# A change to a kernel

A Trainium2 kernel in raw Bass. Each change is traced through the code before it is run; then its result is given, and at the end why.

## The inputs

From the reference program:

~~~python
kernel_name = 'mk_prb_d2_jaxref_r8_cc28c2'
~~~

The reference program's inputs, by name, type and shape:

~~~text
L0_attn_x: float32 [4, 256, 256]
L0_attn_in_proj_w: float32 [1160, 256]
L0_attn_conv_w: float32 [640, 4]
L0_attn_conv_b: float32 [640]
L0_attn_dt_bias: float32 [8]
L0_attn_A_log: float32 [8]
L0_attn_D: float32 [8]
L0_attn_norm_w: float32 [512]
L0_attn_out_proj_w: float32 [256, 512]
L0_ffn_ln1_w: float32 [256]
L0_ffn_wq: float32 [256, 2048]
L0_ffn_wk: float32 [256, 512]
L0_ffn_wv: float32 [256, 512]
L0_ffn_wo: float32 [2048, 256]
L0_ffn_ln2_w: float32 [256]
L0_ffn_gate_w: float32 [256, 8]
L0_ffn_w1: float32 [8, 256, 1024]
L0_ffn_w2: float32 [8, 1024, 256]
L0_ffn_w3: float32 [8, 256, 1024]
L1_attn_in_proj_w: float32 [256, 1344]
L1_attn_conv_w: float32 [768, 4]
L1_attn_conv_b: float32 [768]
L1_attn_A_log: float32 [64]
L1_attn_D: float32 [64]
L1_attn_dt_bias: float32 [64]
L1_attn_norm_w: float32 [512]
L1_attn_out_proj_w: float32 [512, 256]
L1_ffn_gate_w: float32 [16, 256]
L1_ffn_w_gate: float32 [16, 176, 256]
L1_ffn_w_up: float32 [16, 176, 256]
L1_ffn_w_down: float32 [16, 256, 176]
~~~

## The kernel

This version passes the check below. Parts that the changes do not touch are left out, as marked.

~~~python
from contextlib import ExitStack
import numpy as np
import concourse.bass as bass
from concourse import mybir
from concourse.alu_op_type import AluOpType as ALU
F32 = mybir.dt.float32
F32R = mybir.dt.float32r
BF16 = mybir.dt.bfloat16
ACT = mybir.ActivationFunctionType
X = mybir.AxisListType.X
P = 128
B, S, H = 4, 256, 256
T = B * S
KH = H // P
HALF = 512
NHALF = T // HALF
TT = T // P
# ... lines 18 to 21 left out
NHQ, NKV, D = 32, 8, 64
QT = NHQ * D // P
KT = NKV * D // P
X0, F0, TOP0 = 8, 1024, 2
# ... lines 26 to 33 left out
def half(hf):
    return slice(hf * HALF, (hf + 1) * HALF)
# ... lines 36 to 40 left out
def wait_after(eng, sem, n):
    if not (isinstance(n, int) and n <= 0):
        eng.wait_ge(sem, n)
def product3(nc, out, w_hi, w_lo, x_hi, x_lo, start, stop):
    nc.tensor.matmul(out, w_hi, x_hi, start=start, stop=False)
    nc.tensor.matmul(out, w_hi, x_lo, start=False, stop=False)
    return nc.tensor.matmul(out, w_lo, x_hi, start=False, stop=stop)
def norm_phase(nc, new, name, src, dst, ones, eps, centred, weight=None, hi=None, lo=None, ready=None):
    n = src.shape[1]
    width = n * P
    with ExitStack() as ctx:
        sb, sem = new(ctx)
# ... lines 53 to 144 left out
def mixer_project(nc, new, name, w_dram, cw_dram, xn_hi, xn_lo, conv_outs, gate_s, dt, cp, dt_rows, tiles, mup, dcol, bias_col, da_dram,
# ... lines 146 to 149 left out
    with ExitStack() as ctx:
        sb, sem = new(ctx)
# ... lines 152 to 248 left out
def turn_phase(nc, new, name, conv_x, bt, dt, cp, DT, x_tok, b_tok, dt_tok, cp_tok, ident):
    n, nh = bt.shape[0], DT.stop - DT.start
    with ExitStack() as ctx:
        sb, sem = new(ctx)
# ... lines 253 to 284 left out
def scan0_phase(nc, new, conv_x, bt, ct, x_tok, b_tok, dt_tok, cp_tok, da_dram, delta_dram, d_col, gate_s, y_t, ident):
    with ExitStack() as ctx:
        sb, sem = new(ctx)
# ... lines 288 to 298 left out
        through = sb("through", [P, NH0, P0])
# ... lines 300 to 303 left out
        ps_o = ctx.enter_context(nc.psum_tensor("s0_o", [P, HALF], F32))
        ps_t = ctx.enter_context(nc.psum_tensor("s0_t", [P, 2, HALF], F32))
# ... lines 306 to 363 left out
        def _(dve):
            dve.wait_ge(ld_delta, 16)
            for b, first, last in turns(dve, B):
                for c in range(2):
# ... lines 368 to 375 left out
                    nc.vector.tensor_tensor(m[:, c], decay[:, c], ps_g[:, c, 0:Q0].unsqueeze(1).to_broadcast([P, NH0, Q0]),
                                            ALU.mult).then_inc(m_made, 1)
                    if c == 0:
                        dve.wait_ge(xd_made, 2 * b + 1)
                        nc.vector.tensor_tensor(xdec[:], xd[:, 0], decay[:, 0, :, Q0 - 1:Q0].to_broadcast([P, NH0, P0]),
                                                ALU.mult).then_inc(xdec_made, 1)
                dve.wait_ge(o_made, b + 1)
                nc.vector.tensor_tensor(through[:], ps_o[:].rearrange("p (h q) -> p h q", q=P0),
                                        cp_tok[:, bass.ds(2 * b + 1, 1), :].rearrange("p a h -> p (a h)").unsqueeze(2).to_broadcast([P, NH0, P0]),
                                        ALU.mult).then_inc(o_scaled, 1)
# ... lines 386 to 388 left out
                nc.vector.tensor_tensor(y_tok[:, 1], ps_y[:, 1], through[:].rearrange("p h q -> p (h q)"), ALU.add).then_inc(y_kept, 1)
# ... lines 390 to 396 left out
def router_phase(nc, new, name, h_t, gw, lower, w_dram, ident, X_, TOP, renorm):
    with ExitStack() as ctx:
        sb, sem = new(ctx)
# ... lines 400 to 408 left out
        ps_t = ctx.enter_context(nc.psum_tensor(name + "_ps_t", [P, NHALF, HALF], F32))
        logits, shifted, exped, weighed, turned, copied, sent, chain = (
            sem(s) for s in ("logits", "shifted", "exped", "weighed", "turned", "copied", "sent", "chain"))
# ... lines 412 to 424 left out
        def _(act):
# ... lines 426 to 428 left out
            nc.scalar.activation(w_t[:].rearrange("e (a t) -> e a t", a=NHALF), ps_t[0:X_], ACT.Copy).then_inc(copied, 1)
# ... lines 430 to 435 left out
        def _(dve):
# ... lines 437 to 446 left out
            nc.vector.tensor_tensor(d[:], l3, mx[:].unsqueeze(2).to_broadcast(wide), ALU.subtract).then_inc(shifted, 1)
# ... lines 448 to 464 left out
def split_phase(nc, new, src, hi, lo):
    with ExitStack() as ctx:
        sb, sem = new(ctx)
        his = sem("his")
        block = ctx.enter_context(nc.Block())
        @block.scalar
        def _(act):
            for hf in range(NHALF):
                nc.scalar.activation(hi[:, :, half(hf)], src[:, :, half(hf)], ACT.Copy).then_inc(his, 1)
# ... lines 474 to 478 left out
def mixer_out_phase(nc, new, name, y_t, w_dram, addends, dst):
    n = y_t.shape[1]
    with ExitStack() as ctx:
        sb, sem = new(ctx)
# ... lines 483 to 488 left out
        loaded, w_his, y_his, w_los, y_los, made, chain = (
            sem(s) for s in ("loaded", "w_his", "y_his", "w_los", "y_los", "made", "chain"))
# ... lines 491 to 495 left out
        def _(act):
            for hf in range(NHALF):
                nc.scalar.activation(y_hi[:, :, half(hf)], y_t[:, :, half(hf)], ACT.Copy).then_inc(y_his, 1)
                if hf == 0:
                    act.wait_ge(loaded, 16)
                    nc.scalar.activation(w_hi[:], w_raw[:], ACT.Copy).then_inc(w_his, 1)
        @block.gpsimd
        def _(pool):
            pool.wait_ge(w_his, 1)
            nc.gpsimd.tensor_tensor(w_lo[:], w_raw[:], w_hi[:].bitcast(F32), ALU.subtract).then_inc(w_los, 1)
# ... lines 506 to 517 left out
        def _(dve):
            for hf in range(NHALF):
                dve.wait_ge(y_his, hf + 1)
                nc.vector.tensor_tensor(y_lo[:, :, half(hf)], y_t[:, :, half(hf)], y_hi[:, :, half(hf)].bitcast(F32),
                                        ALU.subtract).then_inc(y_los, 1)
            done = 0
            for hf in range(NHALF):
                for m in range(KH):
                    dve.wait_ge(made, hf * KH + m + 1)
                    for i, a in enumerate(addends):
                        src = ps[:, m, hf] if i == 0 else dst[:, m, half(hf)]
                        nc.vector.tensor_tensor(dst[:, m, half(hf)], src, a[:, m, half(hf)], ALU.add).then_inc(chain, 1)
                        done += 1
                        dve.wait_ge(chain, done)
def keys_values_phase(nc, new, io, hn_hi, hn_lo, kz, v_tok):
    with ExitStack() as ctx:
        sb, sem = new(ctx)
# ... lines 535 to 538 left out
        loaded, w_his, w_los, made, low_took, high_took, v_took, zeroed = (
            sem(s) for s in ("loaded", "w_his", "w_los", "made", "low_took", "high_took", "v_took", "zeroed"))
# ... lines 541 to 543 left out
        def _(sp):
            sp.dma_start(w_raw[:, 0], io["wk"].rearrange("(k p) n -> p k n", p=P)).then_inc(loaded, 16)
            sp.dma_start(w_raw[:, 1], io["wv"].rearrange("(k p) n -> p k n", p=P)).then_inc(loaded, 16)
# ... lines 547 to 551 left out
        def _(pe):
            pe.wait_ge(w_los, 1)
            for n in range(nk + TT):
# ... lines 555 to 557 left out
                for k in range(KH):
                    if n < nk:
                        f = slice(n // 2 * P, (n // 2 + 1) * P)
                        mm = product3(nc, ps[:, n % 8], w_hi[:, 0, k, f], w_lo[:, 0, k, f],
                                      hn_hi[:, k, half(n % 2)], hn_lo[:, k, half(n % 2)], k == 0, k == KH - 1)
                    else:
                        tok = slice((n - nk) * P, (n - nk + 1) * P)
                        mm = product3(nc, ps[:, n % 8], hn_hi[:, k, tok], hn_lo[:, k, tok],
                                      w_hi[:, 1, k], w_lo[:, 1, k], k == 0, k == KH - 1)
                mm.then_inc(made, 1)
        @block.scalar
        def _(act):
            act.wait_ge(loaded, 32)
            nc.scalar.activation(w_hi[:], w_raw[:], ACT.Copy).then_inc(w_his, 1)
            for n in range(nk):
                act.wait_ge(made, n + 1)
                nc.scalar.activation(kz[0:D, 0, n // 2, half(n % 2)], ps[0:D, n % 8], ACT.Copy).then_inc(low_took, 1)
            for t in range(0, TT, 2):
                act.wait_ge(made, nk + t + 1)
                nc.scalar.activation(v_tok[:, t, :], ps[:, (nk + t) % 8], ACT.Copy).then_inc(v_took, 1)
        @block.vector
        def _(dve):
            dve.wait_ge(w_his, 1)
            nc.vector.tensor_tensor(w_lo[:], w_raw[:], w_hi[:].bitcast(F32), ALU.subtract).then_inc(w_los, 1)
            for n in range(nk):
                dve.wait_ge(made, n + 1)
                nc.vector.tensor_copy(kz[D:P, 1, n // 2, half(n % 2)], ps[D:P, n % 8]).then_inc(high_took, 1)
            for t in range(1, TT, 2):
                dve.wait_ge(made, nk + t + 1)
# ... lines 587 to 593 stand in the diff
        wq_hi, wo_hi = sb("wq_hi", [P, 2, KH, P], F32R), sb("wo_hi", [P, 2, H], F32R)
        wq_lo, wo_lo = sb("wq_lo", [P, 2, KH, P], F32R), sb("wo_lo", [P, 2, H], F32R)
        q = sb("q", [P, 2, T])
        vs = sb("vs", [P, TT, P])
        probs = sb("probs", [P, 2, 6 * P])
        pt_a = sb("pt_a", [P, 2, 2, 2 * P])
# ... lines 600 to 635 stand in the diff
                pool.wait_ge(wq_his, NI * m + i + 1)
                nc.gpsimd.tensor_tensor(wq_lo[:, i % 2], wq_raw[:, i % 2], wq_hi[:, i % 2].bitcast(F32), ALU.subtract).then_inc(wq_los, 1)
# ... lines 638 to 686 stand in the diff
                s0 = ps_s0[:, b % 2, 0:2 * P].rearrange("p (h k) -> p h k", h=2)
                kzm = kz[:, :, bass.ds(m, 1), :].rearrange("p h a t -> p h (a t)")
                nc.tensor.matmul(s1, q[:, i % 2, tok + P:tok + S], kzm[:, :, tok:tok + S], start=True, stop=False)
                nc.tensor.matmul(s1[:, :, P:], ident_bf, mask_bf.unsqueeze(1).to_broadcast(both), start=False, stop=True)
                nc.tensor.matmul(s0, q[:, i % 2, tok:tok + P], kzm[:, :, tok:tok + P], start=True, stop=False)
                nc.tensor.matmul(s0, ident_bf, mask_bf.unsqueeze(1).to_broadcast(both), start=False, stop=True).then_inc(s_made, 1)
            def turn(m, i, b):
                u = NU * m + 4 * i + b
                p = probs[:, b % 2]
                pe.wait_ge(p_made, u + 1)
                wait_after(pe, pta_copied, u)
                for h in range(2):
# ... lines 699 to 766 stand in the diff
                parts = ((ps_s1[:, b % 2, 0:2 * P], 0, 2 * P), (ps_s1[:, b % 2, 2 * P:4 * P], 2 * P, 2 * P),
                         (ps_s0[:, b % 2, 0:P], 4 * P, P), (ps_s0[:, b % 2, P:2 * P], 5 * P, P))
                for n, (src, c, w) in enumerate(parts):
                    op = nc.scalar.activation(probs[:, b % 2, c:c + w], src, ACT.Exp, bias=nb[:, b % 2, n:n + 1], scale=SCALE,
                                              accum_out=rs[:, b % 2, n:n + 1])
                op.then_inc(exp_made, 1)
            def take_pt(m, i, b):
# ... lines 774 to 808 stand in the diff
                nc.vector.reduce_max(mx[:, b % 2, 0:2], ps_s1[:, b % 2].rearrange("p (h k) -> p h k", h=2), axis=X)
# ... lines 810 to 859 stand in the diff
        self.nc, self.w_dram, self.func, self.t_hi, self.t_lo, self.acc = nc, w_dram, func, t_hi, t_lo, acc
        self.raw_ab, self.raw_c = sb("raw_ab", [P, 2, 2, H]), sb("raw_c", [P, 2, H])
        self.ab_hi, self.ab_lo = sb("ab_hi", [P, 2, 2, H], F32R), sb("ab_lo", [P, 2, 2, H], F32R)
        self.c_hi, self.c_lo = sb("c_hi", [P, 2, H], F32R), sb("c_lo", [P, 2, H], F32R)
        self.r, self.rc, self.g = sb("r", [P, 2, HALF]), sb("rc", [P, 2, HALF]), sb("g", [P, 2, HALF])
        self.g_hi, self.g_lo = sb("g_hi", [P, 2, HALF], F32R), sb("g_lo", [P, 2, HALF], F32R)
        self.ps_u = ctx.enter_context(nc.psum_tensor(name + "_u", [P, 2, HALF], F32))
        self.ps_v = ctx.enter_context(nc.psum_tensor(name + "_v", [P, 2, HALF], F32))
        self.ps_y = ctx.enter_context(nc.psum_tensor(name + "_y", [P, KH, HALF], F32))
        self.ld_ab, self.ld_c = [sem("ld_ab0"), sem("ld_ab1")], [sem("ld_c0"), sem("ld_c1")]
        (self.ab_his, self.ab_los, self.c_his, self.c_los, self.u_made, self.r_made, self.rc_made, self.g_made, self.g_his,
         self.g_los, self.y_made, self.y_added, self.cleared) = (
            sem(s) for s in ("ab_his", "ab_los", "c_his", "c_los", "u_made", "r_made", "rc_made", "g_made", "g_his", "g_los",
                             "y_made", "y_added", "cleared"))
    def load(self, sp, t, j):
        src = self.w_dram[bass.ds(2 * t + j, 1)].rearrange("a p j n -> p (a j) n")
        wait_after(sp, self.ab_los, 2 * t + j - 1)
        sp.dma_start(self.raw_ab[:, j], src[:, 0:2]).then_inc(self.ld_ab[j], 16)
        wait_after(sp, self.c_los, 2 * t + j - 1)
        sp.dma_start(self.raw_c[:, j], src[:, 2]).then_inc(self.ld_c[j], 16)
    def up(self, pe, t, s):
        nc, (hf, j), n = self.nc, divmod(s, 2), 4 * t + s
# ... lines 882 to 884 left out
        for ps, i in ((self.ps_u, 0), (self.ps_v, 1)):
            for k in range(KH):
                f = slice(k * P, (k + 1) * P)
                mm = product3(nc, ps[:, j], self.ab_hi[:, j, i, f], self.ab_lo[:, j, i, f],
                              self.t_hi[:, k, half(hf)], self.t_lo[:, k, half(hf)], k == 0, k == KH - 1)
        mm.then_inc(self.u_made, 1)
    def down(self, pe, t, s):
        nc, (hf, j), n = self.nc, divmod(s, 2), 4 * t + s
# ... lines 893 to 897 left out
        for d in range(KH):
            f = slice(d * P, (d + 1) * P)
# ... lines 900 to 911 left out
    def split_ab_hi(self, act, t, j):
        act.wait_ge(self.ld_ab[j], 16 * (t + 1))
        wait_after(act, self.u_made, 4 * t - 1 + j)
        self.nc.scalar.activation(self.ab_hi[:, j], self.raw_ab[:, j], ACT.Copy).then_inc(self.ab_his, 1)
    def split_c_hi(self, act, t, j):
        act.wait_ge(self.ld_c[j], 16 * (t + 1))
        wait_after(act, self.y_made, 4 * t - 1 + j)
        self.nc.scalar.activation(self.c_hi[:, j], self.raw_c[:, j], ACT.Copy).then_inc(self.c_his, 1)
    def act_step(self, act, t, s, first, last):
# ... lines 921 to 927 left out
        wait_after(act, self.rc_made, n - 1)
# ... lines 929 to 933 left out
        self.nc.scalar.activation(self.g_hi[:, j], self.g[:, j], ACT.Copy).then_inc(self.g_his, 1)
    def split_c_lo(self, pool, t, j):
        pool.wait_ge(self.c_his, 2 * t + j + 1)
        self.nc.gpsimd.tensor_tensor(self.c_lo[:, j], self.raw_c[:, j], self.c_hi[:, j].bitcast(F32),
                                     ALU.subtract).then_inc(self.c_los, 1)
    def pool_step(self, pool, t, s, router):
        (hf, j), n = divmod(s, 2), 4 * t + s
        pool.wait_ge(self.r_made, n + 1)
        self.nc.gpsimd.tensor_tensor(self.rc[:, j], self.r[:, j], router, ALU.mult).then_inc(self.rc_made, 1)
        if s < 2:
            self.split_c_lo(pool, t, s)
    def dve_start(self, dve):
        self.nc.vector.memset(self.acc[:], 0.0).then_inc(self.cleared, 1)
        dve.wait_ge(self.cleared, 1)
    def split_ab_lo(self, dve, t, j):
        dve.wait_ge(self.ab_his, 2 * t + j + 1)
        self.nc.vector.tensor_tensor(self.ab_lo[:, j], self.raw_ab[:, j], self.ab_hi[:, j].bitcast(F32),
                                     ALU.subtract).then_inc(self.ab_los, 1)
    def add_y(self, dve, t, hf):
        dve.wait_ge(self.y_made, 4 * t + 2 * hf + 2)
        op = self.nc.vector.tensor_tensor(self.acc[:, :, half(hf)], self.ps_y[:], self.acc[:, :, half(hf)], ALU.add)
        op.then_inc(self.y_added, 1)
    def dve_step(self, dve, t, s, first, last):
        nc, j, n = self.nc, s % 2, 4 * t + s
        if s == 0 and first:
            self.split_ab_lo(dve, t, 0)
            self.split_ab_lo(dve, t, 1)
        if s >= 2 and not last:
            self.split_ab_lo(dve, t + 1, s - 2)
        if s == 3:
            self.add_y(dve, t, 0)
        if s == 1 and not first:
            self.add_y(dve, t - 1, 1)
        dve.wait_ge(self.rc_made, n + 1)
        nc.vector.tensor_tensor(self.g[:, j], self.rc[:, j], self.ps_v[:, j], ALU.mult).then_inc(self.g_made, 1)
        dve.wait_ge(self.g_his, n + 1)
        nc.vector.tensor_tensor(self.g_lo[:, j], self.g[:, j], self.g_hi[:, j].bitcast(F32), ALU.subtract).then_inc(self.g_los, 1)
    def dve_end(self, dve, t):
        self.add_y(dve, t, 1)
def experts0_phase(nc, new, io, t_hi, t_lo, cw_dram, moe_t):
    NT = FT0 // 2
# ... lines 975 to 995 stand in the diff
        @block.tensor
        def _(pe):
            for e, first, last in turns(pe, X0):
                for t in range(NT):
                    for s in range(4):
                        x.pe_step(pe, NT * e + t, s, first and t == 0)
# ... lines 1002 to 1020 stand in the diff
            for e, first, last in turns(dve, X0):
                for t in range(NT):
                    for s in range(4):
                        x.dve_step(dve, NT * e + t, s, first and t == 0, last and t == NT - 1)
            x.dve_end(dve, NT * X0 - 1)
def router_segments(q):
    out, p = [], 0
    while p < P:
        e = (q * P + p) // F1
        stop = min(P, (e + 1) * F1 - q * P)
        out.append((e, p, stop))
        p = stop
    return out if len(out) > 1 else [(out[0][0], 0, P // 2), (out[0][0], P // 2, P)]
def experts1_phase(nc, new, io, t_hi, t_lo, cw_dram, moe_t):
    NT = FT1 // 2
    with ExitStack() as ctx:
        sb, sem = new(ctx)
        x = Experts(nc, ctx, new, "x1", io["x1_w"], ACT.Silu, t_hi, t_lo, moe_t)
        router = sb("router", [P, 2, T])
        ld_router = [sem("ld_router0"), sem("ld_router1")]
        nc.scalar.preload_act_table(ACT.Silu)
        block = ctx.enter_context(nc.Block())
        @block.sync
        def _(sp):
            for t in range(NT):
                for j in range(2):
                    x.load(sp, t, j)
                    if t > 0:
                        sp.wait_ge(x.rc_made, 4 * (t - 1) + 3 + j)
                    for e, a, z in router_segments(2 * t + j):
                        sp.dma_start(router[a:z, j], cw_dram[e:e + 1].partition_broadcast(z - a)).then_inc(ld_router[j], 16)
        @block.tensor
        def _(pe):
            for t, first, last in turns(pe, NT):
                for s in range(4):
                    x.pe_step(pe, t, s, first)
            x.pe_end(pe, NT - 1)
# ... lines 1058 to 1063 left out
        def _(pool):
            for t, first, last in turns(pool, NT):
                for s in range(4):
                    if s < 2:
                        pool.wait_ge(ld_router[s], 32 * (t + 1))
# ... lines 1069 to 1076 left out
def scan1_phase(nc, new, conv_x, bt, ct, x_tok, b_tok, dt_tok, cp_tok, da_dram, tot_dram, delta_dram, d_col, y_t, ident):
    with ExitStack() as ctx:
        sb, sem = new(ctx)
# ... lines 1080 to 1091 left out
        through = sb("through", [P, E1])
# ... lines 1093 to 1096 left out
        ps_o = ctx.enter_context(nc.psum_tensor("s1_o", [P, HALF], F32))
        ps_t = ctx.enter_context(nc.psum_tensor("s1_t", [P, HALF], F32))
        (tot_sent, ld_delta, ld_tot, ld_da, staged, g_made, scanned, m_made, xd_made, xbd_made, xdec_made, y_made, s_made, decayed,
         s_kept, o_made, o_scaled, y_kept, turned, y_out, cleared, state_clear) = (sem(s) for s in (
# ... lines 1101 to 1105 left out
        def _(sp):
            def load_decays(c):
                for b in range(B):
                    sp.dma_start(da[b * Q1:(b + 1) * Q1, :],
                                 da_dram[bass.ds(c * B + b, 1)].rearrange("c h l -> c (h l)").partition_broadcast(Q1)).then_inc(ld_da, 16)
# ... lines 1111 to 1114 left out
            sp.dma_start(tot[:].rearrange("p c n -> p (c n)"),
                         tot_dram.rearrange("(o c) h -> o (c h)", o=1).partition_broadcast(P)).then_inc(ld_tot, 16)
# ... lines 1117 to 1120 left out
        def _(pool):
            nc.gpsimd.memset(xbd[:], 0.0).then_inc(cleared, 1)
            nc.gpsimd.memset(state[:], 0.0).then_inc(state_clear, 1)
            for c, first, last in turns(pool, NC1):
                wait_after(pool, s_made, c)
                wait_after(pool, o_made, c)
# ... lines 1127 to 1129 left out
                nc.gpsimd.tensor_copy(bs[:], b_tok[:, bass.ds(c, 1), :].rearrange("p a n -> p (a n)")).then_inc(staged, 1)
                pool.wait_ge(o_made, c + 1)
                pool.wait_ge(ld_tot, 16)
                st = state[:].rearrange("n b (h q) -> n (b h) q", q=P1)
                nc.gpsimd.tensor_tensor(st, st, tot[:, bass.ds(c, 1), :].rearrange("p a n -> p (a n)").unsqueeze(2).to_broadcast([P, B * NH1, P1]),
                                        ALU.mult).then_inc(decayed, 1)
        @block.tensor
        def _(pe):
            for c, first, last in turns(pe, NC1):
                pe.wait_ge(staged, c + 1)
                for b in range(B):
                    rows = slice(b * Q1, (b + 1) * Q1)
# ... lines 1142 to 1145 left out
                for b in range(B):
                    rows = slice(b * Q1, (b + 1) * Q1)
                    mm = nc.tensor.matmul(ps_o[rows, :], cts[:, rows], state[:, b], start=True, stop=True, tile_position=(0, b * Q1))
                mm.then_inc(o_made, 1)
                pe.wait_ge(xdec_made, c + 1)
                for b in range(B):
                    rows = slice(b * Q1, (b + 1) * Q1)
                    mm = nc.tensor.matmul(ps_s[:, b], bs[rows, :], xdec[rows].rearrange("p h q -> p (h q)"), start=True, stop=True,
                                          tile_position=(b * Q1, 0))
                mm.then_inc(s_made, 1)
# ... lines 1156 to 1167 left out
        def _(act):
            act.wait_ge(cleared, 1)
            for c, first, last in turns(act, NC1):
                act.wait_ge(xd_made, c + 1)
                for b in range(B):
                    rows = slice(b * Q1, (b + 1) * Q1)
# ... lines 1174 to 1176 left out
        def _(dve):
            dve.wait_ge(ld_delta, 16)
            for c, first, last in turns(dve, NC1):
                dve.wait_ge(ld_da, 64 * (c + 1))
                nc.vector.tensor_tensor_scan(decay[:].rearrange("p h l -> p (h l)"), da[:], delta[:], 0.0,
                                             ALU.mult, ALU.add).then_inc(scanned, 1)
                nc.vector.tensor_tensor(xd[:], x_tok[:, bass.ds(c, 1), :].rearrange("p a (h q) -> p (a h) q", q=P1),
                                        dt_tok[:, bass.ds(c, 1), :].rearrange("p a h -> p (a h)").unsqueeze(2).to_broadcast([P, NH1, P1]),
                                        ALU.mult).then_inc(xd_made, 1)
                dve.wait_ge(xd_made, c + 1)
                dve.wait_ge(scanned, c + 1)
                nc.vector.tensor_tensor(xdec[:], xd[:], decay[:, :, Q1 - 1:Q1].to_broadcast([P, NH1, P1]),
                                        ALU.mult).then_inc(xdec_made, 1)
                dve.wait_ge(g_made, c + 1)
                nc.vector.tensor_tensor(m[:], decay[:], ps_g[:, 0:Q1].unsqueeze(1).to_broadcast([P, NH1, Q1]),
                                        ALU.mult).then_inc(m_made, 1)
                dve.wait_ge(o_made, c + 1)
                nc.vector.tensor_tensor(through[:].rearrange("p (h q) -> p h q", q=P1), ps_o[:].rearrange("p (h q) -> p h q", q=P1),
                                        cp_tok[:, bass.ds(c, 1), :].rearrange("p a h -> p (a h)").unsqueeze(2).to_broadcast([P, NH1, P1]),
                                        ALU.mult).then_inc(o_scaled, 1)
                dve.wait_ge(s_made, c + 1)
# ... lines 1198 to 1203 left out
                for hq in range(HQ):
                    for b in range(B):
                        rows, cols = slice(b * Q1, (b + 1) * Q1), slice(hq * P, (hq + 1) * P)
# ... lines 1207 to 1229 left out
def program(nc, io, out):
    count = [0]
    def new(ctx):
        count[0] += 1
        n = count[0]
        def sb(name, shape, dt=F32):
            return ctx.enter_context(nc.sbuf_tensor(f"t{n}_{name}", shape, dt))
        mine = []
        def sem(name):
            mine.append(nc.alloc_semaphore(f"s{n}_{name}"))
            return mine[-1]
# ... lines 1241 to 1246 left out
    with ExitStack() as whole:
        sb, sem = new(whole)
# ... lines 1249 to 1313 left out
        with ExitStack() as layer:
            sbl, _ = new(layer)
            attn_t = sbl("attn_t", [P, KH, T])
            with ExitStack() as att:
                sba, _ = new(att)
                hn = sba("hn", [P, KH, T])
                hn_hi, hn_lo = sba("hn_hi", [P, KH, T], F32R), sba("hn_lo", [P, KH, T], F32R)
                kz, v_tok = sba("kz", [P, 2, KT, T]), sba("v_tok", [P, TT, NKV * D])
# ... lines 1322 to 1405 left out
    a["wq_tiles"] = np.ascontiguousarray(wq.transpose(2, 1, 0, 3))
    a["wo_tiles"] = np.ascontiguousarray(g["L0_ffn_wo"].reshape(NHQ, D, H)[order].reshape(QT, P, H))
# ... lines 1408 to 1423 left out
def build(nc, arrays):
    io = {k: nc.dram_tensor(f"in_{k}", v.shape, mybir.dt.from_np(v.dtype), kind="ExternalInput").ap() for k, v in arrays.items()}
# ... lines 1426 to 1436 left out
~~~

## The check

Each version is built for the chip and then run in the instruction-level simulator with its race detector on. The run must end, and the outputs must be finite and agree with the reference within bounds. A version can fail by a data race, a semaphore race, a deadlock, NaN or inf, wrong values, a read of memory that it has not written, or a refusal by the build. The simulator fills memory that was never written with NaN and refuses most reads of bytes that still belong to an earlier tile.

## Change 1, to the kernel above

~~~diff
--- before.py
+++ after.py
@@ -587,7 +587,9 @@
                 nc.vector.tensor_copy(v_tok[:, t, :], ps[:, (nk + t) % 8])
 def attention_phase(nc, new, io, hn_hi, hn_lo, kz, v_tok, attn_t, ident, ident_bf, mask_bf):
     SCALE = float(D) ** -0.5
-    NI, NU = 4, 16
+    NI = NHQ // NKV
+    NU = NI * B
+    AHEAD = 2
     with ExitStack() as ctx:
         sb, sem = new(ctx)
         wq_raw, wo_raw = sb("wq_raw", [P, 2, KH, P]), sb("wo_raw", [P, 2, H])
@@ -600,36 +602,40 @@
         pt_b = sb("pt_b", [P, 2, 2, P])
         mx, nb = sb("mx", [P, 2, 4]), sb("nb", [P, 2, 4])
         rs, ri = sb("rs", [P, 2, 4]), sb("ri", [P, 2, 4])
-        o_t = sb("o_t", [P, 2, T])
         o_hi, o_lo = sb("o_hi", [P, 2, T], F32R), sb("o_lo", [P, 2, T], F32R)
         ps_a = ctx.enter_context(nc.psum_tensor("at_a", [P, 2, HALF], F32))
         ps_s1 = ctx.enter_context(nc.psum_tensor("at_s1", [P, 2, HALF], F32))
         ps_s0 = ctx.enter_context(nc.psum_tensor("at_s0", [P, 2, HALF], F32))
         ps_t = ctx.enter_context(nc.psum_tensor("at_t", [P, 2, HALF], F32))
         ld_q, ld_o = [sem("ld_q0"), sem("ld_q1")], [sem("ld_o0"), sem("ld_o1")]
-        (wq_his, wq_los, wo_his, wo_los, q_made, q_low, q_high, v_staged, s_made, maxed, nb_made, exp_made,
-         inverted, p_made, ta_made, tb_made, pta_copied, ptb_copied, o_made, o_copied, o_his, o_los, wo_made, wo_taken,
-         cleared) = (
-            sem(s) for s in ("wq_his", "wq_los", "wo_his", "wo_los", "q_made", "q_low", "q_high", "v_staged",
-                             "s_made", "maxed", "nb_made", "exp_made", "inverted", "p_made", "ta_made", "tb_made",
-                             "pta_copied", "ptb_copied", "o_made", "o_copied", "o_his", "o_los", "wo_made", "wo_taken",
-                             "cleared"))
+        (wq_his, wq_los, wo_his, wo_los, q_made, q_taken, v_staged, s_made, maxed, nb_made, exp_made, inverted, p_made,
+         ta_made, tb_made, pta_copied, ptb_copied, o_made, o_his, o_los, wo_made, wo_taken, cleared) = (
+            sem(s) for s in ("wq_his", "wq_los", "wo_his", "wo_los", "q_made", "q_taken", "v_staged", "s_made", "maxed",
+                             "nb_made", "exp_made", "inverted", "p_made", "ta_made", "tb_made", "pta_copied",
+                             "ptb_copied", "o_made", "o_his", "o_los", "wo_made", "wo_taken", "cleared"))
         nc.scalar.preload_act_table(ACT.Exp)
         block = ctx.enter_context(nc.Block())
+        def later(m, i, b, n):
+            k = 4 * i + b + n
+            if k >= NU:
+                m, k = m + 1, k - NU
+            return None if isinstance(m, int) and m >= KT else (m, k // B, k % B)
+        def next_tile(m, i, n):
+            u = later(m, i, 0, n * B)
+            return u and u[:2]
         @block.sync
         def _(sp):
-            def load(j, i, wait):
-                if wait:
-                    wait_after(sp, wq_los, j - 1)
-                sp.dma_start(wq_raw[:, i % 2], io["wq_tiles"][bass.ds(j, 1)].rearrange("a p k n -> p (a k) n")).then_inc(ld_q[i % 2], 16)
-                if wait:
-                    wait_after(sp, wo_los, j - 1)
-                sp.dma_start(wo_raw[:, i % 2], io["wo_tiles"][bass.ds(j, 1)].rearrange("a p n -> p (a n)")).then_inc(ld_o[i % 2], 16)
+            def load(m, i):
+                j, slot = NI * m + i, i % 2
+                wait_after(sp, wq_los, j - 1)
+                sp.dma_start(wq_raw[:, slot], io["wq_tiles"][bass.ds(j, 1)].rearrange("a p k n -> p (a k) n")).then_inc(ld_q[slot], 16)
+                wait_after(sp, wo_los, j - 1)
+                sp.dma_start(wo_raw[:, slot], io["wo_tiles"][bass.ds(j, 1)].rearrange("a p n -> p (a n)")).then_inc(ld_o[slot], 16)
             for i in range(NI):
-                load(i, i, i >= 2)
+                load(0, i)
             with sp.Fori(1, KT) as m:
                 for i in range(NI):
-                    load(NI * m + i, i, True)
+                    load(m, i)
         @block.gpsimd
         def _(pool):
             def split_q(m, i):
@@ -638,49 +644,51 @@
             def split_o(m, i):
                 pool.wait_ge(wo_his, NI * m + i + 1)
                 nc.gpsimd.tensor_tensor(wo_lo[:, i % 2], wo_raw[:, i % 2], wo_hi[:, i % 2].bitcast(F32), ALU.subtract).then_inc(wo_los, 1)
-            def normalize(m, i, b):
-                u = NU * m + 4 * i + b
-                wait_after(pool, inverted, u + 1)
-                p = probs[:, b % 2]
-                p1 = p[:, 0:4 * P].rearrange("p (h k) -> p h k", h=2)
-                nc.gpsimd.tensor_tensor(p1, p1, ri[:, b % 2, 0:2].unsqueeze(2).to_broadcast([P, 2, 2 * P]), ALU.mult)
-                for n in (2, 3):
-                    p0 = p[:, (2 + n) * P:(3 + n) * P]
-                    op = nc.gpsimd.tensor_scalar(p0, p0, ri[:, b % 2, n:n + 1], None, ALU.mult)
-                op.then_inc(p_made, 1)
+            def stage_v(m, b):
+                wait_after(pool, o_made, NU * m - B + b + 1)
+                nc.gpsimd.tensor_copy(vs[:, 2 * b:2 * b + 2], v_tok[:, 2 * b:2 * b + 2, bass.ds(m * P, P)]).then_inc(v_staged, 1)
+            split_q(0, 0)
+            split_q(0, 1)
+            for b in range(B):
+                stage_v(0, b)
             for m, first, last in turns(pool, KT):
-                split_q(m, 0)
-                wait_after(pool, o_made, NU * m)
-                nc.gpsimd.tensor_copy(vs[:], v_tok[:, :, bass.ds(m * P, P)]).then_inc(v_staged, 1)
                 for i in range(NI):
-                    for b in range(B):
-                        normalize(m, i, b)
-                        if b == 0:
-                            if i + 1 < NI:
-                                split_q(m, i + 1)
-                            split_o(m, i)
+                    split_o(m, i)
+                    ahead = next_tile(m, i, 2)
+                    if ahead:
+                        split_q(*ahead)
+                    if i == NI - 1 and not last:
+                        for b in range(B):
+                            stage_v(m + 1, b)
         @block.tensor
         def _(pe):
-            def q_proj(m, i):
+            def project_q(m, i, hf):
                 j = NI * m + i
-                pe.wait_ge(wq_los, j + 1)
-                wait_after(pe, q_low, j)
-                wait_after(pe, q_high, j)
-                wait_after(pe, wo_taken, 4 * (NI * m + max(i - 1, 0)))
-                for hf in range(NHALF):
-                    for k in range(KH):
-                        mm = product3(nc, ps_a[:, hf], wq_hi[:, i % 2, k], wq_lo[:, i % 2, k],
-                                      hn_hi[:, k, half(hf)], hn_lo[:, k, half(hf)], k == 0, k == KH - 1)
-                    mm.then_inc(q_made, 1)
+                if hf == 0:
+                    pe.wait_ge(wq_los, j + 1)
+                wait_after(pe, wo_taken, 4 * (j - 2) + (1 if hf == 0 else 3))
+                for k in range(KH):
+                    mm = product3(nc, ps_a[:, hf], wq_hi[:, i % 2, k], wq_lo[:, i % 2, k],
+                                  hn_hi[:, k, half(hf)], hn_lo[:, k, half(hf)], k == 0, k == KH - 1)
+                mm.then_inc(q_made, 1)
+            def project_o(m, i, hf, queries):
+                j = NI * m + i
+                if hf == 0:
+                    pe.wait_ge(wo_los, j + 1)
+                pe.wait_ge(o_los, 4 * j + 2 * hf + 2)
+                for d in range(KH):
+                    if d == 0:
+                        wait_after(pe, wo_taken, 4 * j + 2 * hf)
+                    elif queries:
+                        pe.wait_ge(q_taken, 2 * (j + 2) + (1 if hf else 0))
+                    f = slice(d * P, (d + 1) * P)
+                    product3(nc, ps_a[:, d if hf == 0 else 1 - d], wo_hi[:, i % 2, f], wo_lo[:, i % 2, f],
+                             o_hi[:, i % 2, half(hf)], o_lo[:, i % 2, half(hf)], True, True).then_inc(wo_made, 1)
             def scores(m, i, b):
                 u = NU * m + 4 * i + b
-                if b == 0:
-                    pe.wait_ge(q_low, NI * m + i + 1)
-                    pe.wait_ge(q_high, NI * m + i + 1)
-                if i or b > 1:
-                    wait_after(pe, exp_made, u - 1)
-                else:
-                    wait_after(pe, exp_made, NU * m)
+                if b % 2 == 0:
+                    pe.wait_ge(q_taken, 2 * (NI * m + i) + b // 2 + 1)
+                wait_after(pe, exp_made, u - 1)
                 both = [P, 2, P]
                 tok = b * S
                 s1 = ps_s1[:, b % 2].rearrange("p (h k) -> p h k", h=2)
@@ -699,68 +707,58 @@
                     nc.tensor.transpose(ps_t[:, 0, 2 * h * P:(2 * h + 1) * P], p[:, (4 + h) * P:(5 + h) * P], ident)
                     mm = nc.tensor.transpose(ps_t[:, 0, (2 * h + 1) * P:(2 * h + 2) * P], p[:, 2 * h * P:(2 * h + 1) * P], ident)
                 mm.then_inc(ta_made, 1)
-                wait_after(pe, o_copied, u)
+                wait_after(pe, ptb_copied, u)
                 for h in range(2):
                     mm = nc.tensor.transpose(ps_t[:, 1, h * P:(h + 1) * P], p[:, (2 * h + 1) * P:(2 * h + 2) * P], ident)
                 mm.then_inc(tb_made, 1)
             def heads_out(m, i, b):
                 u = NU * m + 4 * i + b
+                if i == 0:
+                    pe.wait_ge(v_staged, B * m + b + 1)
                 pe.wait_ge(pta_copied, u + 1)
                 pe.wait_ge(ptb_copied, u + 1)
+                wait_after(pe, o_los, u)
                 for h in range(2):
                     rows = slice(h * D, (h + 1) * D)
                     nc.tensor.matmul(ps_t[rows, 1, 2 * P:4 * P], vs[:, 2 * b, rows], pt_a[:, b % 2, h], start=True, stop=False)
                     mm = nc.tensor.matmul(ps_t[rows, 1, 3 * P:4 * P], vs[:, 2 * b + 1, rows], pt_b[:, b % 2, h], start=False, stop=True)
                 mm.then_inc(o_made, 1)
-            def project(m, i):
-                j = NI * m + i
-                pe.wait_ge(wo_los, j + 1)
-                pe.wait_ge(o_los, j + 1)
-                wait_after(pe, q_low, NI * m + min(i + 2, NI))
-                wait_after(pe, q_high, NI * m + min(i + 2, NI))
-                for n in range(4):
-                    d, hf = n // 2, n % 2
-                    wait_after(pe, wo_taken, 4 * j + max(n - 1, 0))
-                    f = slice(d * P, (d + 1) * P)
-                    product3(nc, ps_a[:, hf], wo_hi[:, i % 2, f], wo_lo[:, i % 2, f],
-                             o_hi[:, i % 2, half(hf)], o_lo[:, i % 2, half(hf)], True, True).then_inc(wo_made, 1)
+            for hf in range(NHALF):
+                project_q(0, 0, hf)
+            for b in range(AHEAD):
+                scores(0, 0, b)
             for m, first, last in turns(pe, KT):
-                q_proj(m, 0)
-                pe.wait_ge(v_staged, m + 1)
-                scores(m, 0, 0)
                 for i in range(NI):
                     for b in range(B):
-                        if b == 1 and i + 1 < NI:
-                            q_proj(m, i + 1)
-                        if b + 1 < B:
-                            scores(m, i, b + 1)
-                        elif i + 1 < NI:
-                            scores(m, i + 1, 0)
                         turn(m, i, b)
+                        following = next_tile(m, i, 1)
+                        if b % 2 == 0 and following:
+                            project_q(*following, b // 2)
+                        if b == 1 and not (first and i == 0):
+                            project_o(*((m, i - 1) if i else (m - 1, NI - 1)), 1, following)
+                        if b == 3:
+                            project_o(m, i, 0, following)
+                        unit = later(m, i, b, AHEAD)
+                        if unit:
+                            scores(*unit)
                         heads_out(m, i, b)
-                        if b == 0 and i > 0:
-                            project(m, i - 1)
-                project(m, NI - 1)
+            project_o(KT - 1, NI - 1, 1, None)
         @block.scalar
         def _(act):
             def split_q(m, i):
                 j = NI * m + i
                 act.wait_ge(ld_q[i % 2], 16 * (NI // 2 * m + i // 2 + 1))
-                if i >= 2:
-                    wait_after(act, q_made, 2 * (j - 1))
+                wait_after(act, q_made, 2 * (j - 1))
                 nc.scalar.activation(wq_hi[:, i % 2], wq_raw[:, i % 2], ACT.Copy).then_inc(wq_his, 1)
             def split_o(m, i):
                 j = NI * m + i
                 act.wait_ge(ld_o[i % 2], 16 * (NI // 2 * m + i // 2 + 1))
-                if i >= 2:
-                    wait_after(act, wo_made, 4 * (j - 1))
-                else:
-                    wait_after(act, wo_made, 4 * NI * m)
+                wait_after(act, wo_made, 4 * (j - 1))
                 nc.scalar.activation(wo_hi[:, i % 2], wo_raw[:, i % 2], ACT.Copy).then_inc(wo_his, 1)
-            def take_q(m, i):
+            def take_q(m, i, hf):
                 j = NI * m + i
-                act.wait_ge(q_made, 2 * j + 2)
-                nc.scalar.activation(q[:, i % 2, half(1)], ps_a[:, 1], ACT.Copy).then_inc(q_high, 1)
+                act.wait_ge(q_made, 2 * j + hf + 1)
+                nc.scalar.activation(q[:, i % 2, half(hf)], ps_a[:, hf], ACT.Copy).then_inc(q_taken, 1)
             def exps(m, i, b):
                 u = NU * m + 4 * i + b
                 wait_after(act, nb_made, u + 1)
@@ -774,35 +772,33 @@
                 u = NU * m + 4 * i + b
                 act.wait_ge(ta_made, u + 1)
                 nc.scalar.activation(pt_a[:, b % 2].rearrange("p h q -> p (h q)"), ps_t[:, 0], ACT.Copy).then_inc(pta_copied, 1)
-            def split_out(m, i):
-                act.wait_ge(o_copied, NU * m + 4 * (i + 1))
-                nc.scalar.activation(o_hi[:, i % 2], o_t[:, i % 2], ACT.Copy).then_inc(o_his, 1)
+            def take_o(m, i, b):
+                u = NU * m + 4 * i + b
+                act.wait_ge(o_made, u + 1)
+                nc.scalar.activation(o_hi[:, i % 2, b * S:(b + 1) * S], ps_t[:, 1, 2 * P:4 * P], ACT.Copy).then_inc(o_his, 1)
+            split_q(0, 0)
+            split_q(0, 1)
+            for hf in range(NHALF):
+                take_q(0, 0, hf)
+            for b in range(AHEAD):
+                exps(0, 0, b)
             for m, first, last in turns(act, KT):
-                split_q(m, 0)
-                take_q(m, 0)
-                exps(m, 0, 0)
                 for i in range(NI):
                     for b in range(B):
-                        if b == 0:
-                            if i + 1 < NI:
-                                split_q(m, i + 1)
+                        take_pt(m, i, b)
+                        following, ahead = next_tile(m, i, 1), next_tile(m, i, 2)
+                        if b % 2 == 0 and following:
+                            take_q(*following, b // 2)
+                        if b == 1 and ahead:
+                            split_q(*ahead)
+                        if b == 1:
                             split_o(m, i)
-                        if b == 1 and i + 1 < NI:
-                            take_q(m, i + 1)
-                        if b + 1 < B:
-                            exps(m, i, b + 1)
-                        elif i + 1 < NI:
-                            exps(m, i + 1, 0)
-                        if b == 0 and i > 0:
-                            split_out(m, i - 1)
-                        take_pt(m, i, b)
-                split_out(m, NI - 1)
+                        unit = later(m, i, b, AHEAD)
+                        if unit:
+                            exps(*unit)
+                        take_o(m, i, b)
         @block.vector
         def _(dve):
-            def take_q(m, i):
-                j = NI * m + i
-                dve.wait_ge(q_made, 2 * j + 1)
-                nc.vector.tensor_copy(q[:, i % 2, half(0)], ps_a[:, 0]).then_inc(q_low, 1)
             def maxima(m, i, b):
                 u = NU * m + 4 * i + b
                 dve.wait_ge(s_made, u + 1)
@@ -810,50 +806,49 @@
                 nc.vector.reduce_max(mx[:, b % 2, 2:4], ps_s0[:, b % 2, 0:2 * P].rearrange("p (h k) -> p h k", h=2), axis=X).then_inc(maxed, 1)
                 dve.wait_ge(maxed, u + 1)
                 nc.vector.tensor_scalar(nb[:, b % 2], mx[:, b % 2], -SCALE, None, ALU.mult).then_inc(nb_made, 1)
-            def invert(m, i, b):
+            def normalize(m, i, b):
                 u = NU * m + 4 * i + b
                 dve.wait_ge(exp_made, u + 1)
                 nc.vector.reciprocal(ri[:, b % 2], rs[:, b % 2]).then_inc(inverted, 1)
+                dve.wait_ge(inverted, u + 1)
+                for n, (c, w) in enumerate(((0, 2 * P), (2 * P, 2 * P), (4 * P, P), (5 * P, P))):
+                    p = probs[:, b % 2, c:c + w]
+                    op = nc.vector.tensor_scalar(p, p, ri[:, b % 2, n:n + 1], None, ALU.mult)
+                op.then_inc(p_made, 1)
             def take_pt(m, i, b):
                 u = NU * m + 4 * i + b
                 dve.wait_ge(tb_made, u + 1)
                 nc.vector.tensor_copy(pt_b[:, b % 2].rearrange("p h q -> p (h q)"), ps_t[:, 1, 0:2 * P]).then_inc(ptb_copied, 1)
-            def take_o(m, i, b):
+            def split_o(m, i, b):
                 u = NU * m + 4 * i + b
-                dve.wait_ge(o_made, u + 1)
-                nc.vector.tensor_copy(o_t[:, i % 2, b * S:(b + 1) * S], ps_t[:, 1, 2 * P:4 * P]).then_inc(o_copied, 1)
-            def split_out(m, i):
-                dve.wait_ge(o_his, NI * m + i + 1)
-                nc.vector.tensor_tensor(o_lo[:, i % 2], o_t[:, i % 2], o_hi[:, i % 2].bitcast(F32), ALU.subtract).then_inc(o_los, 1)
-            def take_projection(m, i):
+                dve.wait_ge(o_his, u + 1)
+                o = (slice(None), i % 2, slice(b * S, (b + 1) * S))
+                nc.vector.tensor_tensor(o_lo[o], ps_t[:, 1, 2 * P:4 * P], o_hi[o].bitcast(F32), ALU.subtract).then_inc(o_los, 1)
+            def take_projection(m, i, hf):
                 j = NI * m + i
-                for n in range(4):
-                    d, hf = n // 2, n % 2
-                    dve.wait_ge(wo_made, 4 * j + n + 1)
-                    nc.vector.tensor_tensor(attn_t[:, d, half(hf)], ps_a[:, hf], attn_t[:, d, half(hf)], ALU.add).then_inc(wo_taken, 1)
+                for d in range(KH):
+                    dve.wait_ge(wo_made, 4 * j + 2 * hf + d + 1)
+                    nc.vector.tensor_tensor(attn_t[:, d, half(hf)], ps_a[:, d if hf == 0 else 1 - d],
+                                            attn_t[:, d, half(hf)], ALU.add).then_inc(wo_taken, 1)
             nc.vector.memset(attn_t[:], 0.0).then_inc(cleared, 1)
             dve.wait_ge(cleared, 1)
+            for b in range(AHEAD):
+                maxima(0, 0, b)
+                normalize(0, 0, b)
             for m, first, last in turns(dve, KT):
-                take_q(m, 0)
-                maxima(m, 0, 0)
-                invert(m, 0, 0)
                 for i in range(NI):
                     for b in range(B):
-                        last = i + 1 == NI and b + 1 == B
-                        ni, nb_ = (i, b + 1) if b + 1 < B else (i + 1, 0)
-                        if b == 1 and i + 1 < NI:
-                            take_q(m, i + 1)
-                        if not last:
-                            maxima(m, ni, nb_)
                         take_pt(m, i, b)
-                        if not last:
-                            invert(m, ni, nb_)
-                        take_o(m, i, b)
-                        if b == 0 and i > 0:
-                            split_out(m, i - 1)
-                            take_projection(m, i - 1)
-                split_out(m, NI - 1)
-                take_projection(m, NI - 1)
+                        if b == 1 and not (first and i == 0):
+                            take_projection(*((m, i - 1) if i else (m - 1, NI - 1)), 1)
+                        if b == 3:
+                            take_projection(m, i, 0)
+                        unit = later(m, i, b, AHEAD)
+                        if unit:
+                            maxima(*unit)
+                            normalize(*unit)
+                        split_o(m, i, b)
+            take_projection(KT - 1, NI - 1, 1)
 class Experts:
     def __init__(self, nc, ctx, new, name, w_dram, func, t_hi, t_lo, acc):
         sb, sem = new(ctx)
@@ -975,21 +970,17 @@
     with ExitStack() as ctx:
         sb, sem = new(ctx)
         x = Experts(nc, ctx, new, "x0", io["x0_w"], ACT.Relu, t_hi, t_lo, moe_t)
-        router = sb("router", [P, X0, T])
-        ld_router = sem("ld_router")
+        router = sb("router", [P, T])
+        ld_router = [sem("ld_router0"), sem("ld_router1")]
         block = ctx.enter_context(nc.Block())
         @block.sync
         def _(sp):
             for j in range(2):
                 x.load(sp, 0, j)
-            sp.dma_start(router[:, 0], cw_dram[0:1].partition_broadcast(P)).then_inc(ld_router, 16)
             for t in range(1, NT):
                 for j in range(2):
                     x.load(sp, t, j)
             with sp.Fori(1, X0) as e:
-                sp.wait_ge(ld_router, 16 * e)
-                sp.dma_start(router[:, bass.ds(e, 1)].rearrange("p a t -> p (a t)"),
-                             cw_dram[bass.ds(e, 1)].partition_broadcast(P)).then_inc(ld_router, 16)
                 for t in range(NT):
                     for j in range(2):
                         x.load(sp, NT * e + t, j)
@@ -1002,19 +993,25 @@
             x.pe_end(pe, NT * X0 - 1)
         @block.scalar
         def _(act):
+            def load_router(e, hf):
+                act.dma_start(router[:, half(hf)], cw_dram[bass.ds(e, 1), half(hf)].partition_broadcast(P)).then_inc(ld_router[hf], 16)
+            for hf in range(NHALF):
+                load_router(0, hf)
             for e, first, last in turns(act, X0):
                 for t in range(NT):
                     for s in range(4):
                         x.act_step(act, NT * e + t, s, first and t == 0, last and t == NT - 1)
+                        if t == NT - 1 and s % 2 and not last:
+                            act.wait_ge(x.rc_made, 4 * NT * e + 4 * t + s + 1)
+                            load_router(e + 1, s // 2)
         @block.gpsimd
         def _(pool):
             for e, first, last in turns(pool, X0):
                 for t in range(NT):
                     for s in range(4):
-                        if t == 0 and s == 0:
-                            pool.wait_ge(ld_router, 16 * (e + 1))
-                        x.pool_step(pool, NT * e + t, s,
-                                    router[:, bass.ds(e, 1), half(s // 2)].rearrange("p a t -> p (a t)"))
+                        if t == 0 and s % 2 == 0:
+                            pool.wait_ge(ld_router[s // 2], 16 * (e + 1))
+                        x.pool_step(pool, NT * e + t, s, router[:, half(s // 2)])
         @block.vector
         def _(dve):
             x.dve_start(dve)
~~~

### Trace

1. Hunks, in order.
- NI = 32//8 = 4, NU = 16, AHEAD = 2; KT = 4, so j = 4m+i runs 0..15 and u = 4j+b runs 0..63.
- o_t, o_copied, q_low and q_high go; q_taken, `later` and `next_tile` come. Loads use `wait_after` throughout.
- Pool: normalize leaves; vs is staged per batch; split_q runs two tiles ahead.
- PE: project_q and project_o work per half on the two ps_a banks; scores run two units ahead; turn waits ptb_copied instead of o_copied; heads_out waits v_staged and o_los.
- ACT: takes both q halves and writes o_hi from ps_t bank 1.
- DVE: normalizes, writes o_lo from ps_t bank 1, take_projection per half.
- experts0: router shrinks to [P, T], reloaded by ACT per half, two semaphores.

2. Queue starts. PE opens with project_q(0,0,0): `pe.wait_ge(wq_los, 1)`, met by SP load, ACT split_q(0,0), Pool split_q(0,0). Then project_q(0,0,1), scores u0 (q_taken >= 1), scores u1. ACT split_q(0,1) has `wait_after(q_made, 0)`, which is skipped. ACT then runs take_q twice and exps u0, u1. DVE runs maxima and normalize for u0, u1. SP: load j=0 sends wq0, wo0; j=1 sends wq1, wo1; j=2 waits wq_los >= 1, sends wq2, waits wo_los >= 1. The prologue runs through.

3. Tile j=0 by hand.
- b=0: turn u0 (p_made >= 1). project_q(j=1,hf=0) needs wq_los >= 2, given by Pool's prologue; its wo_taken count 4(-1)+1 = -3 is skipped. Does bank 0 still hold q of j=0? scores u0 waited q_taken >= 1, so ACT has read it. scores u2 waits q_taken >= 2 and exp_made >= 1. heads_out u0 waits v_staged >= 1, pta_copied, ptb_copied >= 1.
- b=1 on ACT: take_pt u1, split_q(j=2) waits ld_q[0] >= 32 and q_made >= 2, both met; split_o(0) waits ld_o[0] >= 16. Pool split_o(0) gives wo_los = 1, split_q(2) gives wq_los = 3, and SP goes on to wo2, wq3.
- b=2: project_q(1,1) into bank 1, read earlier under q_taken >= 2. scores u4 waits q_taken >= 3, given at ACT b=0.
- b=3: project_o(0,0): wo_los >= 1, o_los >= 2 (DVE split_o u1). d=0 writes bank 0; scores u4's wait covers ACT's read. For d=1, `queries` is `following`, a non-empty tuple, so the line `pe.wait_ge(q_taken, 2 * (j + 2) + (1 if hf else 0))` waits for 4: ACT take_q(1,1) at b=2. Reached; bank 1 is free.

4. Tile j=1 and a middle tile. At b=0 project_q(2,0) waits wo_taken >= 1, DVE's read of bank 0 for project_o(0,0,d=0). At b=1 project_o(0,1): o_los >= 4; d=0 writes bank 1 after wo_taken >= 2; d=1 writes bank 0 after q_taken >= 5, ACT take_q(2,0) at b=0. At b=2 project_q(2,1) writes bank 1 after wo_taken >= 3, the read of d=0 from bank 1. At b=3 project_o(1,0) d=0 writes bank 0 after wo_taken >= 4. For j=7: project_q(8,0) waits 25, project_q(8,1) waits 27, project_o(7,0) waits 28 and q_taken 18; each matches the same pattern. DVE reads `ps_a[:, d if hf == 0 else 1 - d]`, the index PE writes.

5. Last tile, j=15. `following` is None provided `turns` gives the last m as an int; its lines are left out, and it hands out `last` as a Python flag. project_o(14,1) at b=1, d=1 writes bank 0 with no wait. Who last read bank 0? DVE for project_o(14,0,d=0), count 57; d=0 just waited wo_taken >= 58. Closed. project_o(15,0) at b=3: d=0 waits wo_taken >= 60 and writes bank 0; d=1 writes bank 1, last read at count 59. Closed. Final project_o(15,1): d=0 waits 62, covering both banks.

6. probs slot reuse. exps u+2 writes probs[b%2], which turn u read. The chain is nb_made u+3, s_made u+3, from scores u+2, issued after turn u. The Trainium skill, "PSUM — Partial Sum Buffer", states matmuls complete in program order, so the transposes are done. rs[b%2] was read by reciprocal u, which DVE waited on (`inverted`) before maxima u+2. ri rewrite at normalize u+2 follows exp_made u+3, downstream of turn u's p_made wait. mx and nb: scores u+2 waits exp_made >= u+1, downstream of nb_made u+1. In normalize and exps the increment sits on the last of four instructions; the same PSUM page calls the ScalarE and VectorE queues strict FIFO, the four write disjoint columns.

7. ps_t bank 1. Accesses per unit: PE transposes into columns 0:256, DVE take_pt reads them, PE heads_out writes columns 256:512, ACT take_o reads those, DVE split_o reads those. heads_out u waits ptb_copied >= u+1 and o_los >= u, so it is ordered after all earlier readers. split_o waits o_his >= u+1, so ACT and DVE take turns. Now turn u+1: is its write to bank 1 ordered after the readers of heads_out u? The removed line was `wait_after(pe, o_copied, u)`, which ordered it after the read of columns 256:512. The new line `wait_after(pe, ptb_copied, u)` covers only columns 0:256.
PE order: heads_out u0, then turn u1. Its waits are p_made >= 2 (DVE prologue), pta_copied >= 1 and ptb_copied >= 1, all passed before heads_out u0. ACT order: take_pt u0, take_q, exps u2, take_o u0 (`act.wait_ge(o_made, 1)`), take_pt u1. Nothing PE waits on in turn u1 comes after take_o u0 or DVE split_o u0. So the transposes `ps_t[:, 1, h * P:(h + 1) * P]` of u1 and the reads of `ps_t[:, 1, 2 * P:4 * P]` for u0 are unordered, in one 2 KiB bank, all 128 partitions. By the PSUM page, two engines in the same bank and quadrant collide even at disjoint columns. This is a bank conflict, at every unit from u=1. ACT's take_o u0 is also unordered against DVE take_pt u1 on that bank, since tb_made 2 does not depend on o_his.

8. Other buffers. q slot: take_q(j+1,hf) follows q_made, after scores of tile j-1 on PE. o_hi: take_o of tile j+2 follows o_made, after project_o(j,·). vs: stage_v(m+1,b) waits o_made >= 16m+13+b, the last reader. wq_hi: split_q(j) waits q_made >= 2(j-1), both halves of j-2. wq_lo is chained through wq_his. Operands are legal: no Pool access to PSUM, one PSUM input in split_o, and o_lo = ps - o_hi gives the same value as before.

9. Router. Reload of half 0 waits rc_made >= 4NT·e+4t+2, half 1 waits +4: the last Pool reads of each half. Pool waits `ld_router[s // 2]` >= 16(e+1) at s=0 and s=2. One DMA is in flight per semaphore, since each reload follows reads that followed the previous full 16. rc_made n+1 needs r_made n+1 from act_step, which precedes the wait; those lines are left out.

10. Weighing. The ps_a counts, the slot reuses and the router close on printed lines, and no cycle of waits appears in first, middle or last tiles. The one open finding is step 7: the missing order holds on every schedule, from turn u1 against take_o u0. The bytes are disjoint, so the remaining doubt is whether the detector reports it at bank level; the check counts bank conflicts as races. The forecast is a data race on ps_t bank 1.

Verdict before the run: it fails with a data race (chance of passing: 22 in 100).

### Result

The version failed with a data race.

~~~text
PsumBankConflict: PSUM bank conflict (core 0): Activation READ(at_t) and the earlier PE WRITE(at_t) both use PSUM bank 7, partitions 0-31, and nothing orders them: the earlier instruction is PE instruction #498 and engine Activation is only synchronized with PE instructions through #492.
Prior Instruction I-1836 :  PE Matmult out=[dt.float32@at_t_set+640:[[1024, 128], [1, 128]]] in=[dt.float32@t1_ident_set:[[128, 128], [1, 128]], dt.float32@t14_probs_set+1152:[[1536, 128], [1, 128]]] start_tensor_calc=True stop_tensor_calc=True is_transpose=True tile_size=(128, 128) tile_position=(0, 0)  update:S[s14_tb_made]++1
Current Instruction I-3443 : ACT Activation wait:S[s14_o_made]>=1 out=[dt.float32r@t14_o_hi_set:[[2048, 128], [1, 256]]] in=[dt.float32@at_t_set+768:[[1024, 128], [1, 256]], 0, 1, 0] func=ActivationFunctionType.Copy  update:S[s14_o_his]++1
~~~

## Trying a fix

Step 7 found it: the write at at_t_set+640 is turn u1's h = 1 transpose, and the o_made >= 1 read at +768 is take_o u0. The repair tried here orders `turn` after both o readers. o_los counts the last reader, DVE split_o, which follows ACT's take_o.

~~~diff
--- before.py
+++ after.py
@@ -708,5 +708,5 @@
                     mm = nc.tensor.transpose(ps_t[:, 0, (2 * h + 1) * P:(2 * h + 2) * P], p[:, 2 * h * P:(2 * h + 1) * P], ident)
                 mm.then_inc(ta_made, 1)
-                wait_after(pe, ptb_copied, u)
+                wait_after(pe, o_los, u)
                 for h in range(2):
                     mm = nc.tensor.transpose(ps_t[:, 1, h * P:(h + 1) * P], p[:, (2 * h + 1) * P:(2 * h + 2) * P], ident)
~~~

With o_los >= u, bank 1 is rewritten only after take_o and split_o of unit u-1. ptb_copied >= u is already held from heads_out u-1, and tb_made now also orders take_pt u after take_o u-1. No wait cycle appears: split_o u-1 needs scores u+1 and heads_out u-1, both issued before turn u. The remaining risk is a second fault in left-out lines or in the experts0 router reload. Chance of passing: 87 in 100.

The patched version passed the check.

The run confirms that one wait on `o_los` closes the conflict, with no deadlock; the patched version was not run on a chip. It cures the fault and gives up the overlap of the transposes of u into `ps_t[:, 1]` with `take_o` and `split_o` of u-1. The order of `take_pt` u after `take_o` u-1, which the forecast draws from `tb_made`, did not need the patch: DVE runs `split_o` u-1, with its wait on `o_his`, before `take_pt` u.

## Why change 1 failed

The rule comes from the message and from the Trainium skill, "PSUM — Partial Sum Buffer": two engines in one bank and quadrant at the same time collide, even at disjoint columns. In the kernel before the change, `wait_after(pe, o_copied, u)` held the transposes until the only reader of columns 256:512 had finished.

A chip would be harmed whenever the accesses overlap: that page reports status 1004 and wrong reads (not run here).

The trace in hindsight. Step 7 decided it. Its last sentence is false: DVE's `split_o` of u=0 runs `dve.wait_ge(o_his, u + 1)` before DVE reaches `take_pt` of u=1, so ACT's `take_o` of u=0 is ordered before that read. The result settles step 10's doubt: the detector reports the conflict by bank, though the columns are disjoint. The other unordered pair in step 7, the transposes of u=1 against DVE `split_o` of u=0, was not reported (not run separately); the patched version orders it by waiting on `o_los`. Step 5 rested on the left-out `turns`, and step 9 on the left-out lines of `act_step`.

To carry over. When a change replaces a wait in front of a matmul or transpose into PSUM, or moves a PSUM read to another engine, list every access by another engine to that bank in the same 32-partition quadrants, whatever its columns, reads included, and check that the waits, directly or through a chain, order each of them before or after that write or that moved read.
